# A change to a kernel

A Trainium2 kernel in raw Bass. Each change is traced through the code before it is run; then its result is given, and at the end why.

## The inputs

The reference program's inputs, by name, type and shape:

~~~text
L0_attn_x: float32 [2, 1024, 512]
L0_attn_Wq: float32 [16, 32, 32]
L0_attn_Wdkv: float32 [16, 128, 32]
L0_attn_Wuk: float32 [16, 128, 32]
L0_attn_Wuv: float32 [16, 128, 32]
L0_attn_ln_g: float32 [16, 128]
L0_attn_ln_b: float32 [16, 128]
L0_attn_Wo_h: float32 [16, 32, 32]
L0_attn_Wo: float32 [512, 512]
L0_attn_bo: float32 [512]
L0_ffn_w_gate: float32 [512, 8]
L0_ffn_wi_0: float32 [8, 512, 256]
L0_ffn_wi_1: float32 [8, 512, 256]
L0_ffn_wo: float32 [8, 256, 512]
L0_c: float32 [2, 512]
L0_wmod: float32 [512, 3072]
L1_attn_Wqkv: float32 [512, 1536]
L1_attn_bqkv: float32 [1536]
L1_attn_Wo: float32 [512, 512]
L1_attn_bo: float32 [512]
L1_ffn_W1: float32 [2048, 512]
L1_ffn_W2: float32 [512, 2048]
L1_ffn_W3: float32 [2048, 512]
L1_c: float32 [2, 512]
L1_wmod: float32 [512, 3072]
~~~

## The kernel

This version passes the check below. Parts that the changes do not touch are left out, as marked.

~~~python
from contextlib import ExitStack
import concourse.bass as bass
import numpy as np
from concourse import mybir
P = 128
B, S, D = 2, 1024, 512
TOK = B * S
NT = TOK // P
KC = D // P
H, HD, LAT = 16, 32, 128
HG = P // HD
QB = S // P
QC = 512
NH = S // QC
# ... lines 15 to 23 left out
FR = mybir.dt.float32r
# ... lines 25 to 53 left out
class Modulation:
    SLOTS = 8
    def __init__(self, t, sem):
        self.cT = t.at("cT", [P, 2, KC, B], F32, 128)
        self.sT = t.at("sT", [P, 2 * KC * B], F32, 129)
        self.wide = t.at("mod_wide", [P, 2 * KC, HD], F32, 130)
        self.rows = [t.at(f"mod_rows{layer}", [P, 6, D], F32, (32, 144)[layer]) for layer in range(2)]
        self.pick = t.at("mod_pick", [P, B, P], F32, 143)
        self.masks = t.at("masks", [P, P], F32, 138)
        self.sel = t.at("mod_sel", [P, B], F32, 131)
        self.t1 = t.at("gate_abs", [P, D], F32, 139)
        self.t2 = t.at("gate_sign", [P, D], F32, 141)
        self.ring = [t.at(f"wmod_ring{i}", [P, KC, D], F32, 64 + 8 * i) for i in range(self.SLOTS)]
        self.s_w = [sem(f"mod_w{i}") for i in range(self.SLOTS)]
        self.s_const, self.s_c = sem("mod_const"), sem("mod_c")
        self.s_silu, self.s_pick, self.s_ps = (sem(n) for n in ("mod_silu", "mod_pick", "mod_ps"))
        self.s_ev, self.s_tr, self.s_chain, self.s_out = (
            [sem(f"mod_{n}{layer}") for layer in range(2)] for n in ("ev", "tr", "chain", "out"))
# ... lines 72 to 78 left out
def modulation(nc, t, m, psum, layer, prefetch=None):
    wide, sel = m.wide, m.sel
    cT, sT, t1, t2, masks, ring, s_w, rows, pick = m.cT, m.sT, m.t1, m.t2, m.masks, m.ring, m.s_w, m.rows[layer], m.pick
# ... lines 82 to 89 left out
            def _(sp):
                sp.dma_start(t.const[:, :], t.d_const[:, 0:C_NEG]).then_inc(s_const, 16)
                sp.dma_start(masks[:, :], t.d_const[:, C_NEG:C_TRI]).then_inc(s_const, 16)
                for l in range(2):
                    for b in range(B):
                        src = t.d_c[l][b, :].rearrange("(k p) -> p k", p=P)
                        sp.dma_start(cT[:, l, :, b], src, allow_slow_non_contiguous=True).then_inc(s_c, 16)
                m.load(nc, sp, t, 0)
                prefetch(sp)
                m.load(nc, sp, t, 1)
            @block.scalar
            def _(act):
                act.wait_ge(s_c, 64)
                nc.scalar.activation(sT[:, :], cT[:, :, :, :].rearrange("p l k b -> p (l k b)"),
                                     ACT.Silu).then_inc(s_silu, 1)
# ... lines 105 to 164 left out
class LatentLoads:
    def __init__(self, t, sem):
        self.W = {n: t.at("nat_" + n, [P, H * HD], F32, 144 + 2 * i) for i, n in enumerate(("dkv", "uk", "uv"))}
        self.S2 = {n: t.at("nat_" + n, [P, KC, HD], F32, 150 + i) for i, n in enumerate(("q", "o"))}
        self.lng = t.at("lngT", [P, H], F32, 152)
        self.lnb = t.at("lnbT", [P, H], F32, 153)
        self.s_w = sem("lat_w")
# ... lines 172 to 180 left out
def latent_weights(nc, t, lat, sem, psum):
    W, S2, lng, lnb, s_w = lat.W, lat.S2, lat.lng, lat.lnb, lat.s_w
# ... lines 183 to 193 left out
    with nc.Block() as block:
# ... lines 195 to 217 left out
        def _(dve):
# ... lines 219 to 236 left out
            for i, (n, m) in enumerate(pairs):
                nc.vector.tensor_tensor(blk4(mt[n][:, :]), blk4(psum[2 + i][:, :]), blk, ALU.mult)
                nc.vector.tensor_copy(bdt[m][:, :], psum[4 + i][:, :])
                part = psum[6][:, i * KC * HG:(i + 1) * KC * HG].rearrange("p (g a) -> p g a", a=HG)
# ... lines 241 to 251 left out
def layer_norm(nc, ctx, t, sem, psum, x, h, layer, half, name, loaded=None, save=None, tmp=128, prefetch=None, stats_done=False, saved=None, prepare=None):
# ... lines 253 to 259 left out
    with nc.Block() as block:
        @block.sync
        def _(sp):
            if prefetch is not None:
                prefetch()
            if save is not None:
                sp.dma_start(save, x[:, :, :]).then_inc(s_sv if saved is None else saved, 16)
                if saved is None:
                    sp.wait_ge(s_sv, 16)
# ... lines 269 to 294 left out
        def _(pe):
            for g in range(GR):
                pe.wait_ge(s_xn, g + 1)
                if g >= 2:
                    pe.wait_ge(s_ev, 4 * (g - 1))
                for k in range(KC):
                    for i in range(4):
                        mm = nc.tensor.transpose(psum[4 * (g % 2) + k][:, i * P:(i + 1) * P],
                                                 xn[g % 2][:, i, k * P:(k + 1) * P], t.ident)
                mm.then_inc(s_tr, 1)
        @block.scalar
        def _(act):
            act.wait_ge(s_var, 1)
            nc.scalar.activation(std[:, :], std[:, :], ACT.Sqrt).then_inc(s_std, 1)
            if prepare is not None:
                prepare.high(nc.scalar, 0)
            for g in range(GR):
                act.wait_ge(s_tr, g + 1)
                b = g // NH
                for k in range(KC):
                    at = k * B + b
                    dst = h[:, b, k, (g % NH) * QC:(g % NH + 1) * QC] if half == 0 else h[:, g, k, :]
                    nc.scalar.activation(dst, psum[4 * (g % 2) + k][:, :],
                                         ACT.Identity, scale=t.mod[:, layer, 2 * half + 1, at:at + 1],
                                         bias=t.mod[:, layer, 2 * half, at:at + 1]).then_inc(s_ev, 1)
def latent_keys_values(nc, ctx, t, sem, psum, h, k_all, v_all):
# ... lines 321 to 323 left out
    tmp = [t.at(f"lat_tmp{i}", [P, QC], F32, 144 + 2 * i) for i in range(2)]
    rt = t.at("lat_rt", [P, B * KC, QB, HG], F32, 148)
    s_y, s_prod, s_vt, s_rt, s_rtd, s_wide, s_turn, s_rb, s_kraw, s_mul, s_add, s_v, s_vev = (
        sem(f"lkv_{n}") for n in ("y", "prod", "vt", "rt", "rtd", "wide", "turn", "rb", "kraw", "mul", "add", "v",
# ... lines 328 to 336 left out
    with nc.Block() as block:
# ... lines 338 to 380 left out
        def _(dve):
            for n in range(N):
# ... lines 383 to 386 left out
                nc.vector.tensor_tensor(prod[n % 4][:, :], PY[n % 4][:, :], h[:, b, g, c * QC:(c + 1) * QC],
                                        ALU.mult).then_inc(s_prod, 1)
            dve.wait_ge(s_vt, N)
            nc.vector.tensor_scalar(rt[:, :, :, :].rearrange("p i q a -> p (i q a)"), VT[:, 0:N * SUB * HG], EPS,
                                    None, ALU.add).then_inc(s_rt, 1)
            dve.wait_ge(s_rtd, 1)
            nc.vector.reciprocal(rt[:, :, :, :], rt[:, :, :, :]).then_inc(s_rt, 1)
# ... lines 394 to 402 left out
            for n in range(N):
# ... lines 404 to 408 left out
                nc.vector.tensor_tensor(
# ... lines 410 to 412 left out
                    ALU.mult).then_inc(s_vev, 1)
# ... lines 414 to 417 left out
                nc.vector.tensor_tensor(tmp[n % 2][:, :], PK[n % 2][:, :], turned[n % 2][:, :],
                                        ALU.mult).then_inc(s_mul, 1)
        @block.scalar
        def _(act):
            act.wait_ge(s_rt, 1)
            nc.scalar.activation(rt[:, :, :, :], rt[:, :, :, :], ACT.Sqrt).then_inc(s_rtd, 1)
            for n in range(N):
                act.wait_ge(s_turn, n + 1)
                if n >= 2:
                    act.wait_ge(s_mul, n - 1)
                nc.scalar.activation(turned[n % 2][:, :], PT[n % 2][:, :], ACT.Copy).then_inc(s_rb, 1)
                i, c, _, g = place(n)
                act.wait_ge(s_mul, n + 1)
                nc.scalar.activation(k_all[:, i, c * QC:(c + 1) * QC], tmp[n % 2][:, :], ACT.Identity,
                                     bias=t.kb[:, g:g + 1]).then_inc(s_add, 1)
class QkvLoads:
    def __init__(self, t, sem):
        self.w = t.at("wqkv", [P, 3, KC, D], F32, 128)
        self.bias = t.at("bqkv", [P, 3 * KC], F32, 176)
        self.s_w = sem("qkv_w")
    def load(self, sp, t):
        for part in range(3):
            sp.dma_start(self.w[:, part, :, :],
                         t.d_Wqkv.rearrange("(k p) n -> p k n", p=P)[:, :, part * D:(part + 1) * D]
                         ).then_inc(self.s_w, 16)
        sp.dma_start(self.bias[:, :], t.d_bqkv.rearrange("(c p) -> p c", p=P),
                     allow_slow_non_contiguous=True).then_inc(self.s_w, 16)
def project_qkv(nc, t, ld, sem, psum, h, q_all, k_all, v_all):
    w, bias, s_w = ld.w, ld.bias, ld.s_w
# ... lines 447 to 450 left out
    s_whi, s_wlo, s_hhi, s_hlo, s_ps, s_ev, s_vb = (
# ... lines 452 to 457 left out
    def high(T):
        return here(under_q, T + 1) if T + 1 < GR else here(h_lo, 0)
    with nc.Block() as block:
        @block.tensor
        def _(pe):
            for T in range(GR):
                pe.wait_ge(s_hlo, T + 1)
                hi, lo = high(T), here(h_lo, T)
                for o in range(OUTS):
                    n = T * OUTS + o
                    if T == 0 and o in (0, 1, 2 * KC):
                        pe.wait_ge(s_wlo, (1, 2, 3)[(0, 1, 2 * KC).index(o)])
                    if n >= 8:
                        pe.wait_ge(s_ev, n - 7)
                    for k in range(KC):
                        for r, (a, z) in enumerate(((w_hi, hi), (w_hi, lo), (w_lo, hi))):
                            if o < 2 * KC:
                                part, g = parts[o]
# ... lines 476 to 483 left out
        def _(act):
            act.wait_ge(s_w, 64)
            for T in range(GR):
                if T == GR - 1:
                    act.wait_ge(s_ps, OUTS)
                elif T:
                    act.wait_ge(s_ps, (T - 1) * OUTS + 1)
                nc.scalar.activation(high(T), here(h, T), ACT.Copy).then_inc(s_hhi, 1)
                if T == 0:
                    for part in range(3):
                        nc.scalar.activation(w_hi[:, part, :, :], w[:, part, :, :], ACT.Copy).then_inc(s_whi, 1)
        @block.vector
        def _(dve):
            def low(T):
                dve.wait_ge(s_hhi, T + 1)
                nc.vector.tensor_tensor(here(h_lo, T), here(h, T), high(T).bitcast(F32),
                                        ALU.subtract).then_inc(s_hlo, 1)
            def low_weights(part):
                dve.wait_ge(s_whi, part + 1)
                nc.vector.tensor_tensor(w_lo[:, part, :, :], w[:, part, :, :], w_hi[:, part, :, :].bitcast(F32),
                                        ALU.subtract).then_inc(s_wlo, 1)
            scale = float(HD) ** -0.5
            low(0)
            for part in range(3):
                low_weights(part)
            nc.vector.tensor_copy(t.vb[:, :], bias[:, 2 * KC:3 * KC]).then_inc(s_vb, 1)
            for T in range(GR):
                b, c = divmod(T, NH)
                for o in range(OUTS):
                    n = T * OUTS + o
                    dve.wait_ge(s_ps, n + 1)
                    if o < 2 * KC:
                        part, g = parts[o]
                        nc.vector.tensor_scalar((q_all, k_all)[part][:, b * KC + g, c * QC:(c + 1) * QC],
                                                psum[n % 8][:, :], bias[:, part * KC + g:part * KC + g + 1],
                                                scale if part == 0 else 1.0, ALU.add, ALU.mult).then_inc(s_ev, 1)
                    else:
                        nc.vector.tensor_copy(v_all[:, b * KC:(b + 1) * KC, c * 4 + o - 2 * KC, :],
                                              psum[n % 8][:, :].rearrange("p (g c) -> p g c", g=KC)
                                              ).then_inc(s_ev, 1)
# ... lines 524 to 529 stand in the diff
            [(q, c, a) for q in range(4, QB) for c in range(NH) for a in range(HP)]]
N_S1 = len(S1_UNITS[0]) + len(S1_UNITS[1])
N_S2 = NSTEP * HP
# ... lines 533 to 541 left out
RING = 3
# ... lines 543 to 553 left out
def attention(nc, ctx, t, sem, psum, q_all, k_all, v_all, stack_at, name, o_lo, o_hi, ld):
    TAIL = 128
    qs = [t.at(f"{name}_qs{p}", [P, HP, S], FR, stack_at + 16 * p) for p in range(2)]
    ks = [t.at(f"{name}_ks{p}", [P, HP, S], FR, stack_at + 16 * p + 8) for p in range(2)]
    qh, ql, kh, kl = (t.at(f"{name}_{n}", [P, S], FR, TAIL + 4 * i) for i, n in enumerate(("qh", "ql", "kh", "kl")))
    ve = [t.at(f"{name}_ve{p}", [P, QB, HP, 2 * HD], F32, TAIL + 16 + 4 * p) for p in range(2)]
    pt = [t.at(f"{name}_pt{p}", [P, HP, QC], F32, TAIL + 24 + 4 * p) for p in range(PTS)]
    nm = [t.at(f"{name}_nm{p}", [P, 4, 4, HD], F32, TAIL + 40 + 2 * p) for p in range(2)]
    raw = t.at(f"{name}_raw", [P, 2, N_S1], F32, TAIL + 44)
    neg = t.at(f"{name}_negmax", [P, 2, 4, HP], F32, TAIL + 44.25)
# ... lines 564 to 577 stand in the diff
        return PS1[PLACE[n, what] % RING]
    def item_base(i, p, per):
        return i * (2 * per) + p * per
    with nc.Block() as block:
        @block.sync
        def _(sp):
            def stack(i, p):
                sp.wait_ge(s_split, i * 6 + 6)
                for r, (x, y) in enumerate(((qh, kh), (qh, kl), (ql, kh))):
                    for part, to in ((x, qs[p]), (y, ks[p])):
                        for a in range(HP):
                            src = part[64 * p + HD * a:64 * p + HD * a + HD, :].bitcast(F32)
                            sp.dma_start(to[HD * r:HD * r + HD, a, :].bitcast(F32), src).then_inc(s_st[p], 16)
            def result(i, p):
                sp.wait_ge(s_od, item_base(i, p, NH) + NH)
                for r, dst in enumerate((q_all, k_all)):
                    for a in range(HP):
                        sp.dma_start(dst[64 * p + HD * a:64 * p + HD * a + HD, i, :],
                                     res[p][64 * a + HD * r:64 * a + HD * r + HD, :]).then_inc(s_res[p], 16)
            stack(0, 0)
            stack(0, 1)
            for i in range(1, NI):
# ... lines 600 to 603 left out
            for p in range(2):
                sp.wait_ge(s_st[p], NI * 16 * DMAS)
            ld.load(sp)
            for p in range(2):
# ... lines 608 to 615 stand in the diff
                nc.gpsimd.sem_inc(s_seen, 1)
            def high(i):
                held()
                for x, hi in ((q_all, qh), (k_all, kh)):
                    nc.gpsimd.tensor_copy(hi[:, :], x[:, i, :]).then_inc(s_split, 1)
            def low(i, x, hi, lo, c):
                pool.wait_ge(s_split, i * 6 + 2)
                held()
                part = slice(c * QC, (c + 1) * QC)
                nc.gpsimd.tensor_tensor(lo[:, part], x[:, i, part], hi[:, part].bitcast(F32),
                                        ALU.subtract).then_inc(s_split, 1)
            def select(i, p, s):
                c, tb = STEPS[s]
                at = tb * P - c * QC
                pool.wait_ge(s_exp, item_base(i, p, N_S2) + HP * s + HP)
                held()
# ... lines 632 to 642 stand in the diff
                    at = 64 * p + HD * a
                    ins = nc.gpsimd.tensor_copy(ve[p][:, :, a, 0:HD], v_all[:, i, :, at:at + HD])
# ... lines 645 to 649 left out
            def body(i, first, last):
# ... lines 651 to 655 left out
                if not last:
                    for q in range(2):
                        pool.wait_ge(s_st[q], i * (16 * DMAS) + 16 * DMAS)
                    high(i + 1)
                    for c in range(2):
                        low(i + 1, q_all, qh, ql, c)
                for s in range(8, NSTEP):
                    select(i, 0, s)
# ... lines 664 to 670 stand in the diff
                    pool.wait_ge(s_pv, item_base(i, 1, NSTEP))
                    values(i + 1, 0)
# ... lines 673 to 685 stand in the diff
                j = PLACE[n, what] - RING
                if j >= 0:
# ... lines 688 to 764 left out
            for i in range(1, NI - 1):
                body(i, False, False)
            body(NI - 1, False, True)
            for s in range(NSTEP - LAG, NSTEP):
                pv(NI - 1, 1, s)
        @block.scalar
        def _(act):
            def rows(i, p, hf):
                act.wait_ge(s_mt, item_base(i, p, 2) + hf + 1)
                for a in range(HP):
                    ins = nc.scalar.activation(qs[p][3 * HD:P, a, hf * QC:(hf + 1) * QC],
                                               bank(2 * i + p, f"turn{hf}")[64 + HD * a:64 + HD * a + HD, :], ACT.Copy)
                ins.then_inc(s_row, 1)
            def store(i, p, c):
                act.wait_ge(s_pv, item_base(i, p, NSTEP) + (4, 12)[c])
# ... lines 780 to 796 stand in the diff
                        u = HP * s + a
                        act.wait_ge(s_s2, item_base(i, p, N_S2) + u + 1)
# ... lines 799 to 808 left out
            for x, hi in ((q_all, qh), (k_all, kh)):
                nc.scalar.activation(hi[:, :], x[:, 0, :], ACT.Copy).then_inc(s_split, 1)
# ... lines 811 to 814 left out
            body(0, True, False)
            for i in range(1, NI - 1):
# ... lines 817 to 826 stand in the diff
                units = S1_UNITS[0] + S1_UNITS[1]
                for u in range(u0, u1):
# ... lines 829 to 832 left out
                    if c == q // 4:
                        nc.vector.tensor_tensor_reduce(out=here, in0=here, in1=t.neg_row[:, QC - n:QC], scale=-1.0,
                                                       scalar=3e38, op0=ALU.add, op1=ALU.min,
# ... lines 836 to 839 left out
                    for hf, end in enumerate((8, 24)):
                        if u + 1 == end:
                            parts(i, p, hf)
            def parts(i, p, hf):
# ... lines 844 to 846 left out
                else:
                    m = neg[:, p, :, :]
                    both = raw[:, p, 8:24].rearrange("p (q c a) -> p q c a", c=NH, a=HP)
# ... lines 850 to 852 left out
                    dve.wait_ge(s_mt, item_base(i, p, 2) + hf - 1)
                hi, lo = nm[hf][:, :, 2:4, 0], nm[hf][:, :, 2:4, 1]
# ... lines 855 to 871 stand in the diff
                    part = slice(c * QC, (c + 1) * QC)
                    nc.vector.tensor_tensor(lo[:, part], x[:, 0, part], hi[:, part].bitcast(F32),
                                            ALU.subtract).then_inc(s_split, 1)
# ... lines 875 to 877 left out
            maxima(0, 0, 0, N_AHEAD)
            def body(i, last):
# ... lines 880 to 904 stand in the diff
        self.bo = t.at(f"{name}_bo", [P, D], F32, 144)
        self.s_w, self.s_b, self.s_whi, self.s_wlo, *self.s_x = t.s_proj[layer]
        self.x, self.x_src, self.d_Wo, self.d_bo = x, x_src, d_Wo, d_bo
    def load(self, sp):
        sp.dma_start(self.wo[:, :, :], self.d_Wo.rearrange("(k p) n -> p k n", p=P)).then_inc(self.s_w, 16)
# ... lines 910 to 927 stand in the diff
                                     "add"))
    with nc.Block() as block:
# ... lines 930 to 935 stand in the diff
                late_load(sp)
                sp.wait_ge(s_ps, NT)
                late.load(sp, late.LATE)
        @block.tensor
# ... lines 940 to 950 stand in the diff
                    pe.wait_ge(s_vbb, 2)
                    for k in range(KC):
                        for r, (v, w) in enumerate(((vbb_hi, wo_hi), (vbb_hi, wo_lo), (vbb_lo, wo_hi))):
                            mm = nc.tensor.matmul(psum[4][:, :], v[:, k, :], w[:, k, :],
                                                  start=(k == 0 and r == 0), stop=(k == KC - 1 and r == 2))
                    mm.then_inc(s_bp, 1)
        @block.vector
        def _(dve):
            wide = t.vb[:, :].unsqueeze(2).broadcast_to([P, KC, P])
            nc.vector.tensor_copy(vbb_hi[:, :, :], wide).then_inc(s_vbb, 1)
            dve.wait_ge(s_vbb, 1)
            nc.vector.tensor_tensor(vbb_lo[:, :, :], wide, vbb_hi[:, :, :].bitcast(F32), ALU.subtract).then_inc(s_vbb, 1)
            dve.wait_ge(s_bp, 1)
            dve.wait_ge(s_b, 16)
# ... lines 965 to 974 stand in the diff
                if n >= 3:
                    dve.wait_ge(s_add, n - 2)
                    nc.vector.bn_stats(t.stats[:, n - 3, :], x[:, n - 3, :]).then_inc(s_stats, 1)
# ... lines 978 to 986 stand in the diff
                nc.gpsimd.tensor_tensor(x[:, n, :], x[:, n, :], tmp[n % TMPS][:, :], ALU.add).then_inc(s_add, 1)
class SparseExperts:
# ... lines 989 to 994 left out
    def __init__(self, t, sem, d_wgate, d_wi, d_wo, d_rows, d_outs):
        self.d_wgate, self.d_wi, self.d_wo, self.d_rows, self.d_outs = d_wgate, d_wi, d_wo, d_rows, d_outs
        self.raw = [t.at(f"moe_wi{e}", [P, KC * 2 * M], F32, 64 + 8 * e) for e in range(E)]
        self.lo = t.at("moe_wi_lo", [P, E, KC * 2 * M], FR, 64)
        self.hi = t.at("moe_wi_hi", [P, E, KC * 2 * M], FR, 0)
        self.wg = t.at("rt_wg", [P, KC, HD], F32, self.ROUTE + 12.25)
        self.const = t.at("rt_const", [P, C_END - C_TRI], F32, self.ROUTE + 12.75)
        self.s_saved, self.s_early, self.s_whi, self.s_wlo = (
            sem(f"moe_{n}") for n in ("saved", "early", "whi", "wlo"))
        self.s_wi = [sem(f"moe_wi{i}") for i in range(E)]
        self.d_const = t.d_const
# ... lines 1006 to 1008 left out
    def high(self, act, group):
        for e in self.GROUPS[group]:
            act.wait_ge(self.s_wi[e], 16)
            if e in self.EARLY:
                act.wait_ge(self.s_saved, 16)
            act.activation(self.hi[:, e, :], self.raw[e][:, :], ACT.Copy).then_inc(self.s_whi, 1)
    def low(self, dve, group):
        for e in self.GROUPS[group]:
            dve.wait_ge(self.s_whi, self.ORDER.index(e) + 1)
            dve.tensor_tensor(self.lo[:, e, :], self.raw[e][:, :], self.hi[:, e, :].bitcast(F32),
                              ALU.subtract).then_inc(self.s_wlo, 1)
# ... lines 1020 to 1022 left out
def sparse_experts(nc, t, sem, psum, moe, h, x, d_res):
    W, R = moe.WORK, moe.ROUTE
# ... lines 1025 to 1052 left out
    RING = 4
# ... lines 1054 to 1063 left out
    wo_hi = [t.at(f"moe_wohi{i}", [P, 2, D], FR, W + 32 + 8 * i) for i in range(3)]
# ... lines 1065 to 1074 left out
    (s_xt, s_xhi, s_xlo, s_up, s_act, s_hid, s_ht, s_hhi, s_hlo, s_ohi, s_olo, s_down, s_out) = (
        sem(f"moe_{n}") for n in ("xt", "xhi", "xlo", "up", "act", "hid", "ht", "hhi", "hlo", "ohi", "olo", "down",
                                  "out"))
    s_back, s_sum, s_new, s_add, s_stats = (sem(f"moe_{n}") for n in ("back", "sum", "new", "add", "stats"))
# ... lines 1079 to 1081 left out
    with nc.Block() as block:
        @block.sync
        def _(sp):
# ... lines 1085 to 1099 left out
            for g in range(NT // 4):
                sp.dma_start(x[:, 4 * g:4 * g + 4, :], d_res[:, 4 * g:4 * g + 4, :]).then_inc(s_back, 16)
# ... lines 1102 to 1109 left out
        def _(pe):
# ... lines 1111 to 1146 left out
            def turn(j):
                pe.wait_ge(s_in[j % RING], 16 * (j // RING + 1))
# ... lines 1149 to 1173 left out
            def down(j):
                pe.wait_ge(s_hlo, j + 1)
                pe.wait_ge(s_olo, j + 1)
# ... lines 1177 to 1184 left out
            pe.wait_ge(moe.s_wlo, E)
# ... lines 1186 to 1376 left out
        def _(pool):
            pool.wait_ge(s_table, 1)
            for s in range(2):
                part = slice(s * NT, (s + 1) * NT)
# ... lines 1381 to 1399 left out
class FeedForwardBuffers:
    BLK = 2 * P
    NB = F // BLK
    def __init__(self, t, sem, name, kib):
        self.raw = [t.at(f"{name}_w{i}", [P, 3, KC * self.BLK], F32, kib + 24 * i) for i in range(2)]
        self.lo = [t.at(f"{name}_wlo{i}", [P, 3, KC * self.BLK], FR, kib + 24 * i) for i in range(2)]
        self.hi = [t.at(f"{name}_whi{i}", [P, 3, KC * self.BLK], FR, kib + 24 * i + 12) for i in range(2)]
        self.s_w = [sem(f"{name}_w{i}") for i in range(2)]
# ... lines 1408 to 1412 left out
def feed_forward(nc, ctx, t, sem, psum, h, h_lo, h_hi, x, bufs, sources, layer, name, at0, d_gates=None):
# ... lines 1414 to 1418 left out
    tmp = t.at(f"{name}_tmp", [P, 4, D], F32, at0 + 12)
# ... lines 1420 to 1441 left out
    with nc.Block() as block:
# ... lines 1443 to 1460 left out
        def _(pe):
# ... lines 1462 to 1478 left out
            def down(i, g, c):
                jj, T = divmod(g, GR)
                pe.wait_ge(s_lo, chunk(i, g, c) + 1)
                if T == 0 and c == 0:
                    pe.wait_ge(s_wlo, (i * 2 + jj) * 3 + 3)
# ... lines 1484 to 1504 left out
        def _(act):
            def weights(i, jj, which):
                if which == 0:
                    act.wait_ge(bufs.s_w[jj], i * 48 + 48)
                nc.scalar.activation(bufs.hi[jj][:, which, :], bufs.raw[jj][:, which, :],
                                     ACT.Copy).then_inc(s_whi, 1)
# ... lines 1511 to 1515 left out
            def high(i, g, c):
                act.wait_ge(s_prod if gated else s_mul, chunk(i, g, c) + 1)
                nc.scalar.activation(hid_hi[c][:, :], hid[c][:, :], ACT.Copy).then_inc(s_hi, 1)
# ... lines 1519 to 1528 left out
            for T in range(GR):
                if T == 1:
                    weights(0, 0, 2)
                nc.scalar.activation(h_hi[:, T, :, :], h[:, T, :, :], ACT.Copy).then_inc(s_hh, 1)
            loop(nc.scalar, body)
        @block.vector
        def _(dve):
            def weights(i, jj, which):
                dve.wait_ge(s_whi, (i * 2 + jj) * 3 + which + 1)
                nc.vector.tensor_tensor(bufs.lo[jj][:, which, :], bufs.raw[jj][:, which, :], bufs.hi[jj][:, which, :].bitcast(F32),
                                        ALU.subtract).then_inc(s_wlo, 1)
            def product(i, g, c):
# ... lines 1541 to 1545 left out
                nc.vector.tensor_tensor(here, act_t[c][:, :], UP1[c][:, :], ALU.mult).then_inc(s_mul, 1)
                if gated:
# ... lines 1548 to 1551 left out
                    nc.vector.tensor_tensor(here, here, gb[T][:, :], ALU.mult).then_inc(s_prod, 1)
            def residual(i, g, final=False):
                T = g % GR
                dve.wait_ge(s_down, chunk(i, g, 1) + 1)
                for sub in range(SUB):
# ... lines 1557 to 1559 left out
                    nc.vector.tensor_tensor(tmp[:, sub, :], ACC[sub][:, :], t.gate[:, layer, 1, T // NH, :],
                                            ALU.mult).then_inc(s_tmp, 1)
                for sub in range(SUB):
# ... lines 1563 to 1565 left out
                    nc.vector.tensor_tensor(here, here, tmp[:, sub, :], ALU.add).then_inc(s_xa, 1)
# ... lines 1567 to 1583 left out
            for T in range(GR):
# ... lines 1585 to 1587 left out
                nc.vector.tensor_tensor(h_lo[:, T, :, :], h[:, T, :, :], h_hi[:, T, :, :].bitcast(F32),
                                        ALU.subtract).then_inc(s_h_split, 1)
# ... lines 1590 to 1592 left out
        def _(pool):
            def body(i, first, last):
                for g in range(PER):
                    for c in range(2):
                        pool.wait_ge(s_hi, chunk(i, g, c) + 1)
                        nc.gpsimd.sem_inc(s_seen, 1)
                        nc.gpsimd.tensor_tensor(hid_lo[c][:, :], hid[c][:, :],
                                                hid_hi[c][:, :].bitcast(F32), ALU.subtract).then_inc(s_lo, 1)
            loop(nc.gpsimd, body)
def ffn_weights(nc, ctx, t, sem, psum, wd, nat, s_nat, spare, store):
# ... lines 1603 to 1607 left out
    with nc.Block() as block:
        @block.sync
        def _(sp):
            for m in range(NBL):
                j = order[2 * m] // 2
                sp.wait_ge(s_hev, m + 1)
                sp.wait_ge(s_dev, m + 1)
                sp.dma_start(store[j, :, :, :], wd[:, 2 * j:2 * j + 2, :]).then_inc(s_st, 16)
        @block.tensor
        def _(pe):
            def hadamard(n):
                c = order[n]
                eighth = done[2] + 2 * (c % 8) + (2 if c >= 8 else 1)
                pe.wait_ge(s_bd, eighth)
                if n >= 8:
                    pe.wait_ge(s_dev if c % 2 else s_hev, n // 2 - 3)
                nc.tensor.matmul(psum[n % 8][:, :], t.had, nat[:, c, :], start=True, stop=True).then_inc(s_had, 1)
            for n in range(FC):
                hadamard(n)
        def product(eng, n):
            eng.wait_ge(s_had, n + 1)
            c = order[n]
            if c % 2 == 0:
                nc.scalar.activation(wd[:, c, :], psum[n % 8][:, :], ACT.Copy).then_inc(s_hev, 1)
# ... lines 1632 to 1634 left out
        def _(act):
            for n in range(0, FC, 2):
                product(act, n)
        def butterfly(eng, mine, cols):
            eng.wait_ge(s_nat, 16 * 4)
            for st in range(4):
# ... lines 1641 to 1645 left out
                for a in range(FC // (2 * w)):
                    at = 2 * d * a if st < 3 else a
                    lo, hi = src[:, at:at + w, cols], src[:, at + d:at + d + w, cols]
                    eng.tensor_tensor(dst[:, at:at + w, cols], lo, hi, ALU.add).then_inc(mine, 1)
                    eng.tensor_tensor(dst[:, at + d:at + d + w, cols], lo, hi, ALU.subtract).then_inc(mine, 1)
        @block.vector
        def _(dve):
            butterfly(dve, s_bd, slice(0, D))
            for n in range(1, FC, 2):
                product(dve, n)
# ... lines 1656 to 1658 left out
def build(nc, d, d_const, d_out):
    ctx = ExitStack()
    with ctx:
        t = Shared()
        def sb(name, shape, dt=F32):
            return ctx.enter_context(nc.sbuf_tensor(name, shape, dt))
        sems = ExitStack()
        used = []
        def sem(name):
            used.append(sems.enter_context(nc.semaphore(name)))
            return used[-1]
        t.s_in = [ctx.enter_context(nc.semaphore(f"moe_in{i}")) for i in range(4)]
# ... lines 1671 to 1676 stand in the diff
        t.had = t.const[:, C_HAD:C_HAD + P]
        t.blk4 = t.const[:, C_BLK:C_BLK + P:HD]
        t.neg_row = sb("neg_row", [P, QC], BF16)
        t.avg = sb("avg", [P, P])
        t.mod = sb("mod", [P, 2, 4, KC * B])
        t.gate = sb("gate", [P, 2, 2, B, D])
# ... lines 1683 to 1689 left out
        def at(name, shape, dt, kib):
            return nc.alloc_sbuf_tensor_at(name, shape, dt, offset=base + int(kib * 1024))
        t.at = at
# ... lines 1693 to 1698 left out
        d_x = d["L0_attn_x"].rearrange("b (n p) d -> p (b n) d", p=P)
        d_res = nc.dram_tensor("x_mid", [P, NT, D], F32, kind="Internal").ap()
        d_rows = nc.dram_tensor("token_rows", [TOK, D], F32, kind="Internal").ap()
        d_outs = nc.dram_tensor("pair_outs", [2 * TOK + 2 * P, D], F32, kind="Internal").ap()
# ... lines 1703 to 1709 left out
                def _(sp):
                    sp.dma_start(d_y, x[:, :, :]).then_inc(s, 16)
                    sp.wait_ge(s, 16)
# ... lines 1713 to 1715 left out
            def _(dve):
                nc.vector.memset(t.eps[:, :], EPS).then_inc(s_eps, 1)
                dve.wait_ge(s_eps, 1)
# ... lines 1719 to 1723 left out
                def _(sp):
                    sp.sem_clear(range(numbers[0], numbers[-1] + 1))
# ... lines 1726 to 1728 left out
        h = region("h_l0a", 32, [P, B, KC, S])
# ... lines 1730 to 1733 left out
        def first_loads(sp):
            lat.load(sp, t)
            load_x(sp, x, d_x, s_x)
        modulation(nc, t, mod, psum, 0, prefetch=first_loads)
        latent_weights(nc, t, lat, sem, psum)
        layer_norm(nc, ctx, t, sem, psum, x, h, 0, 0, "ln0a", loaded=s_x, tmp=144)
        modulation(nc, t, mod, psum, 1)
        k_all = region("k_l0", 64, [P, B * KC, S])
        v_all = region("v_l0", 96, [P, B * KC, QB, P])
# ... lines 1743 to 1750 stand in the diff
        output_projection(nc, ctx, t, sem, psum, o_lo, o_hi, ld, 0, "op0", late=moe, late_load=lambda sp: moe.load(sp, moe.EARLY))
        h = region("h_l0b", 128, [P, NT // 4, KC, QC])
        layer_norm(nc, ctx, t, sem, psum, x, h, 0, 1, "ln0b", tmp=160, stats_done=True, save=d_res, saved=moe.s_saved,
                   prefetch=lambda: moe.early(nc.sync), prepare=moe)
        sparse_experts(nc, t, sem, psum, moe, h, x, d_res)
        renew()
        h = region("h_l1a", 32, [P, B, KC, S])
        qkv = QkvLoads(t, sem)
        layer_norm(nc, ctx, t, sem, psum, x, h, 1, 0, "ln1a", save=d_res, tmp=64, stats_done=True,
                   prefetch=lambda: qkv.load(nc.sync, t))
        q_all, k_all = region("q_l1", 0, [P, B * KC, S]), region("k_l1", 64, [P, B * KC, S])
# ... lines 1762 to 1769 stand in the diff
            for j in range(4):
                sp.dma_start(nat[:, 4 * j:4 * j + 4, :], d["L1_ffn_W2"][:, 4 * j:4 * j + 4, :]).then_inc(s_nat, 16)
        output_projection(nc, ctx, t, sem, psum, o_lo, o_hi, ld, 1, "op1", load_w2)
        wd, spare = region("ffn_wd", 96, [P, FC, D]), region("ffn_spare", 128, [P, FC, D])
        blocks = [d["L1_ffn_W1"], d["L1_ffn_W3"],
                  nc.dram_tensor("ffn_down", [F // (2 * P), P, 2, D], F32, kind="Internal").ap()]
        stored = ffn_weights(nc, ctx, t, sem, psum, wd, nat, s_nat, spare, blocks[2])
        h = region("h_l1b", 0, [P, NT // 4, KC, QC])
        h_lo, h_hi = (at(f"h_l1b_{n}", [P, NT // 4, KC, QC], FR, kib) for n, kib in (("lo", 0), ("hi", 64)))
# ... lines 1779 to 1785 left out
        layer_norm(nc, ctx, t, sem, psum, x, h, 1, 1, "ln1b", tmp=64, stats_done=True, prefetch=first_blocks)
        feed_forward(nc, ctx, t, sem, psum, h, h_lo, h_hi, x, bufs, hidden_block, 1, "ffn", 144)
        finish(x)
_INS = ["L0_attn_x", "L0_attn_Wq", "L0_attn_Wdkv", "L0_attn_Wuk", "L0_attn_Wuv", "L0_attn_ln_g", "L0_attn_ln_b",
        "L0_attn_Wo_h", "L0_attn_Wo", "L0_attn_bo", "L0_ffn_w_gate", "L0_ffn_wi", "L0_ffn_wo",
# ... lines 1791 to 1825 left out
~~~

## The check

Each version is built for the chip and then run in the instruction-level simulator with its race detector on. The run must end, and the outputs must be finite and agree with the reference within bounds. A version can fail by a data race, a semaphore race, a deadlock, NaN or inf, wrong values, a read of memory that it has not written, or a refusal by the build. The simulator fills memory that was never written with NaN and refuses most reads of bytes that still belong to an earlier tile.

## Change 1, to the kernel above

~~~diff
--- before.py
+++ after.py
@@ -524,6 +524,9 @@
                     if o == 2 and T + 1 < GR:
                         low(T + 1)
 HP = 2
+NI = B * KC
+CUT = 2
+PIECE = QC // CUT
 STEPS = [(c, tb) for c in range(NH) for tb in range(4 * c + 4)]
 NSTEP = len(STEPS)
 S1_UNITS = [[(q, 0, a) for q in range(4) for a in range(HP)],
@@ -564,14 +567,10 @@
     res = [t.at(f"{name}_res{p}", [P, S], F32, TAIL + 44.5 + 4 * p) for p in range(2)]
     PS1, PS2, POD = (psum[0], psum[1], psum[7]), psum[2:5], psum[5:7]
     s_st = [sem(f"{name}_stack{p}") for p in range(2)]
-    s_res = [sem(f"{name}_res{p}") for p in range(2)]
+    s_res, s_inv, s_div, s_ohi, s_olo = ld.s_res, ld.s_inv, ld.s_div, ld.s_ohi, ld.s_olo
     (s_seen, s_split, s_ve, s_init, s_s1, s_max, s_nm, s_mt, s_row, s_s2, s_exp, s_sel, s_pv, s_od, s_nch) = (sem(f"{name}_{n}") for n in (
          "seen", "split", "ve", "init", "s1", "max", "nm", "mt", "row", "s2", "exp", "sel", "pv", "od", "nch"))
-    s_inv, s_div, s_ohi, s_olo = (sem(f"{name}_{n}") for n in ("inv", "div", "ohi", "olo"))
-    NI = B * KC
     DMAS = 12
-    CUT = 2
-    PIECE = QC // CUT
     ORDER = ring_order(2 * NI - 1)
     PLACE = {what: j for j, what in enumerate(ORDER)}
     def bank(n, what):
@@ -608,8 +607,6 @@
                 result(NI - 1, p)
             sp.wait_ge(s_s2, NI * 2 * N_S2)
             ld.load_x(sp)
-            for p in range(2):
-                sp.wait_ge(s_res[p], NI * 4 * 16)
         @block.gpsimd
         def _(pool):
             def held():
@@ -632,11 +629,6 @@
                 here = pt[s % PTS][:, :, at:at + P]
                 nc.gpsimd.affine_select(here, here, pattern=[[0, HP], [1, P]], compare_op=ALU.is_ge, fill=0.0,
                                         base=0, channel_multiplier=-1).then_inc(s_sel, 1)
-            def low_part(i, c):
-                pool.wait_ge(s_ohi, i * NH + c + 1)
-                part = slice(c * QC, (c + 1) * QC)
-                nc.gpsimd.tensor_tensor(o_lo[:, i, part], q_all[:, i, part], o_hi[:, i, part].bitcast(F32),
-                                        ALU.subtract).then_inc(s_olo, 1)
             def values(i, p):
                 held()
                 for a in range(HP):
@@ -664,7 +656,7 @@
                     if not last and s < 10:
                         low(i + 1, k_all, kh, kl, s - 8)
                 if i >= 2:
-                    low_part(i - 2, 1)
+                    ld.low_part(nc.gpsimd, i - 2, 1)
                 for s in range(4):
                     select(i, 1, s)
                 if not last:
@@ -673,13 +665,11 @@
                 for s in range(8, NSTEP):
                     select(i, 1, s)
                 if i >= 1:
-                    low_part(i - 1, 0)
+                    ld.low_part(nc.gpsimd, i - 1, 0)
             body(0, True, False)
             for i in range(1, NI - 1):
                 body(i, False, False)
             body(NI - 1, False, True)
-            low_part(NI - 2, 1)
-            low_part(NI - 1, 0)
         @block.tensor
         def _(pe):
             def bank_free(n, what):
@@ -780,17 +770,13 @@
                 if c == 0 and not (isinstance(i, int) and i == 0):
                     act.wait_ge(s_res[p], i * 64)
                 nc.scalar.activation(res[p][:, c * QC:(c + 1) * QC], POD[c][:, :], ACT.Copy).then_inc(s_od, 1)
-            def high_part(i, c):
-                act.wait_ge(s_div, (i * NH + c + 1) * CUT)
-                part = slice(c * QC, (c + 1) * QC)
-                nc.scalar.activation(o_hi[:, i, part], q_all[:, i, part], ACT.Copy).then_inc(s_ohi, 1)
             def item(i, p, prev, nxt):
                 for s, (c, tb) in enumerate(STEPS):
                     at = max(0, tb * P - c * QC)
                     if s == 9 and p == 0 and i >= 2:
-                        high_part(i - 2, 1)
+                        ld.high_part(nc.scalar, i - 2, 1)
                     if s == 9 and p == 1 and i >= 1:
-                        high_part(i - 1, 0)
+                        ld.high_part(nc.scalar, i - 1, 0)
                     if s >= PTS or prev is not None:
                         act.wait_ge(s_pv, item_base(i, p, NSTEP) + s - PTS + 1)
                     for a in range(HP):
@@ -817,10 +803,6 @@
                 body(i, False, False)
             body(NI - 1, False, True)
             store(NI - 1, 1, 1)
-            ld.high(nc.scalar)
-            high_part(NI - 2, 1)
-            for c in range(NH):
-                high_part(NI - 1, c)
         @block.vector
         def _(dve):
             def maxima(i, p, u0, u1):
@@ -855,17 +837,6 @@
                 nc.vector.tensor_copy(hi.bitcast(FR), m).then_inc(s_nch, 1)
                 dve.wait_ge(s_nch, item_base(i, p, 3) + (1, 3)[hf])
                 nc.vector.tensor_tensor(lo, m, hi, ALU.subtract).then_inc(s_nm, 1)
-            def share(i, c):
-                for p in range(2):
-                    dve.wait_ge(s_res[p], (i + 1) * 64)
-                for u in range(CUT):
-                    part = slice(c * QC + u * PIECE, c * QC + (u + 1) * PIECE)
-                    nc.vector.reciprocal(k_all[:, i, part], k_all[:, i, part]).then_inc(s_inv, 1)
-                for u in range(CUT):
-                    part = slice(c * QC + u * PIECE, c * QC + (u + 1) * PIECE)
-                    dve.wait_ge(s_inv, (i * NH + c) * CUT + u + 1)
-                    nc.vector.tensor_tensor(q_all[:, i, part], q_all[:, i, part], k_all[:, i, part],
-                                            ALU.mult).then_inc(s_div, 1)
             dve.wait_ge(s_split, 2)
             for x, hi, lo in ((q_all, qh, ql), (k_all, kh, kl)):
                 for c in range(2):
@@ -880,25 +851,21 @@
                 for it, nxt in (((i, 0), (i, 1)), ((i, 1), None if last else (i + 1, 0))):
                     maxima(*it, N_AHEAD, N_S1)
                     if it[1] == 0 and i >= 2:
-                        share(i - 2, 1)
+                        ld.share(nc.vector, i - 2, 1)
                     if it[1] == 1 and i >= 1:
-                        share(i - 1, 0)
+                        ld.share(nc.vector, i - 1, 0)
                     if nxt is not None:
                         maxima(*nxt, 0, N_AHEAD)
             body(0, False)
             for i in range(1, NI - 1):
                 body(i, False)
             body(NI - 1, True)
-            ld.low(nc.vector)
-            share(NI - 2, 1)
-            share(NI - 1, 0)
-            share(NI - 1, 1)
-            dve.wait_ge(s_ohi, NI * NH)
-            part = slice(QC, 2 * QC)
-            nc.vector.tensor_tensor(o_lo[:, NI - 1, part], q_all[:, NI - 1, part], o_hi[:, NI - 1, part].bitcast(F32),
-                                    ALU.subtract).then_inc(s_olo, 1)
+            ld.split(nc.vector)
+            ld.share(nc.vector, NI - 2, 1)
 class ProjectionLoads:
-    def __init__(self, t, name, layer, d_Wo, d_bo, x, x_src):
+    def __init__(self, t, name, layer, d_Wo, d_bo, x, x_src, o, o_lo, o_hi, den):
+        self.o, self.o_lo, self.o_hi, self.den = o, o_lo, o_hi, den
+        self.s_inv, self.s_div, self.s_ohi, self.s_olo, *self.s_res = t.s_share[layer]
         self.wo = t.at(f"{name}_wo", [P, KC, D], F32, 128)
         self.wo_lo = t.at(f"{name}_wo_lo", [P, KC, D], FR, 128)
         self.wo_hi = t.at(f"{name}_wo_hi", [P, KC, D], FR, 136)
@@ -910,18 +877,38 @@
     def load_x(self, sp):
         for g in range(NT // 4):
             sp.dma_start(self.x[:, 4 * g:4 * g + 4, :], self.x_src[:, 4 * g:4 * g + 4, :]).then_inc(self.s_x[g], 16)
-    def high(self, act):
-        act.wait_ge(self.s_w, 16)
-        act.activation(self.wo_hi[:, :, :], self.wo[:, :, :], ACT.Copy).then_inc(self.s_whi, 1)
-    def low(self, dve):
+    def split(self, dve):
+        dve.wait_ge(self.s_w, 16)
+        dve.tensor_copy(self.wo_hi[:, :, :], self.wo[:, :, :]).then_inc(self.s_whi, 1)
         dve.wait_ge(self.s_whi, 1)
         dve.tensor_tensor(self.wo_lo[:, :, :], self.wo[:, :, :], self.wo_hi[:, :, :].bitcast(F32),
                           ALU.subtract).then_inc(self.s_wlo, 1)
+    def share(self, dve, i, c):
+        for p in range(2):
+            dve.wait_ge(self.s_res[p], (i + 1) * 64)
+        for u in range(CUT):
+            part = slice(c * QC + u * PIECE, c * QC + (u + 1) * PIECE)
+            dve.reciprocal(self.den[:, i, part], self.den[:, i, part]).then_inc(self.s_inv, 1)
+        for u in range(CUT):
+            part = slice(c * QC + u * PIECE, c * QC + (u + 1) * PIECE)
+            dve.wait_ge(self.s_inv, (i * NH + c) * CUT + u + 1)
+            dve.tensor_tensor(self.o[:, i, part], self.o[:, i, part], self.den[:, i, part],
+                              ALU.mult).then_inc(self.s_div, 1)
+    def high_part(self, act, i, c):
+        act.wait_ge(self.s_div, (i * NH + c + 1) * CUT)
+        part = slice(c * QC, (c + 1) * QC)
+        act.activation(self.o_hi[:, i, part], self.o[:, i, part], ACT.Copy).then_inc(self.s_ohi, 1)
+    def low_part(self, pool, i, c):
+        pool.wait_ge(self.s_ohi, i * NH + c + 1)
+        part = slice(c * QC, (c + 1) * QC)
+        pool.tensor_tensor(self.o_lo[:, i, part], self.o[:, i, part], self.o_hi[:, i, part].bitcast(F32),
+                           ALU.subtract).then_inc(self.s_olo, 1)
 def output_projection(nc, ctx, t, sem, psum, o_lo, o_hi, ld, layer, name, prefetch=None, late=None, late_load=None):
     bo, x, s_b, s_x, wo_hi, wo_lo = ld.bo, ld.x, ld.s_b, ld.s_x, ld.wo_hi, ld.wo_lo
     shift = t.at(f"{name}_shift", [P, D], F32, 170)
     vbb_hi, vbb_lo = (t.at(f"{name}_vbb_{n}", [P, KC, P], FR, 172 + 2 * i) for i, n in enumerate(("hi", "lo")))
     TMPS = 4
+    RING = psum[0:4] + psum[5:8]
     tmp = [t.at(f"{name}_tmp{i}", [P, D], F32, 152 + 2 * i) for i in range(TMPS)]
     s_stats, s_vbb, s_bp, s_shift, s_ps, s_sum, s_tmp, s_add = (
         sem(f"{name}_{n}") for n in ("stats", "vbb", "bp", "shift", "ps", "sum", "tmp",
@@ -930,6 +917,7 @@
         @block.sync
         def _(sp):
             sp.dma_start(bo[:, :], ld.d_bo.rearrange("(o n) -> o n", o=1).broadcast_to([P, D])).then_inc(s_b, 16)
+            sp.wait_ge(ld.s_div, NI * NH * CUT)
             if prefetch is not None:
                 prefetch(sp)
             if late is not None:
@@ -940,11 +928,16 @@
         def _(pe):
             for n in range(NT):
                 b, q = divmod(n, QB)
-                if n >= 4:
-                    pe.wait_ge(s_sum, n - 3)
+                if n == 0:
+                    pe.wait_ge(ld.s_wlo, 1)
+                    pe.wait_ge(ld.s_olo, (NI - 1) * NH - 1)
+                if b == B - 1 and q % 4 == 0:
+                    pe.wait_ge(ld.s_olo, (NI - 1) * NH + q // 4 + 1)
+                if n >= len(RING):
+                    pe.wait_ge(s_sum, n - len(RING) + 1)
                 for k in range(KC):
                     for r, (o, w) in enumerate(((o_hi, wo_hi), (o_hi, wo_lo), (o_lo, wo_hi))):
-                        mm = nc.tensor.matmul(psum[n % 4][:, :], o[:, b * KC + k, q * P:(q + 1) * P], w[:, k, :],
+                        mm = nc.tensor.matmul(RING[n % len(RING)][:, :], o[:, b * KC + k, q * P:(q + 1) * P], w[:, k, :],
                                               start=(k == 0 and r == 0), stop=(k == KC - 1 and r == 2))
                 mm.then_inc(s_ps, 1)
                 if n == 0:
@@ -965,10 +958,13 @@
             nc.vector.tensor_tensor(shift[:, :], psum[4][:, :], bo[:, :], ALU.add).then_inc(s_shift, 1)
             dve.wait_ge(s_shift, 1)
             for n in range(NT):
+                if n in (1, 3):
+                    ld.share(nc.vector, NI - 1, n // 2)
                 dve.wait_ge(s_ps, n + 1)
                 if n >= TMPS:
                     dve.wait_ge(s_add, n - TMPS + 1)
-                nc.vector.tensor_tensor(tmp[n % TMPS][:, :], psum[n % 4][:, :], shift[:, :], ALU.add).then_inc(s_sum, 1)
+                nc.vector.tensor_tensor(tmp[n % TMPS][:, :], RING[n % len(RING)][:, :], shift[:, :],
+                                        ALU.add).then_inc(s_sum, 1)
                 dve.wait_ge(s_sum, n + 1)
                 nc.vector.tensor_tensor(tmp[n % TMPS][:, :], tmp[n % TMPS][:, :], t.gate[:, layer, 0, n // QB, :],
                                         ALU.mult).then_inc(s_tmp, 1)
@@ -978,9 +974,17 @@
             dve.wait_ge(s_add, NT)
             for n in range(NT - 3, NT):
                 nc.vector.bn_stats(t.stats[:, n, :], x[:, n, :]).then_inc(s_stats, 1)
+        @block.scalar
+        def _(act):
+            ld.high_part(nc.scalar, NI - 2, 1)
+            for c in range(NH):
+                ld.high_part(nc.scalar, NI - 1, c)
         @block.gpsimd
         def _(pool):
+            ld.low_part(nc.gpsimd, NI - 2, 1)
             for n in range(NT):
+                if n in (3, 5):
+                    ld.low_part(nc.gpsimd, NI - 1, n // 5)
                 if n % 4 == 0:
                     pool.wait_ge(s_x[n // 4], 16)
                 pool.wait_ge(s_tmp, n + 1)
@@ -1671,6 +1675,8 @@
         t.s_st = [ctx.enter_context(nc.semaphore(f"moe_st{i}")) for i in range(2)]
         t.s_proj = [[ctx.enter_context(nc.semaphore(f"proj{layer}_{n}"))
                      for n in ("w", "b", "whi", "wlo", *(f"x{g}" for g in range(NT // 4)))] for layer in range(2)]
+        t.s_share = [[ctx.enter_context(nc.semaphore(f"share{layer}_{n}"))
+                      for n in ("inv", "div", "ohi", "olo", "res0", "res1")] for layer in range(2)]
         psum = [ctx.enter_context(nc.psum_tensor(f"bank{i}", [P, QC], F32)) for i in range(8)]
         t.const = sb("const", [P, C_NEG])
         t.ident, t.blk = t.const[:, C_ID:C_ID + P], t.const[:, C_BLK:C_BLK + P]
@@ -1743,8 +1749,8 @@
         latent_keys_values(nc, ctx, t, sem, psum, h, k_all, v_all)
         q_all = h[:, :, :, :].rearrange("p b k s -> p (b k) s")
         x = region("x_l0b", 0, [P, NT, D])
-        ld = ProjectionLoads(t, "op0", 0, d["L0_attn_Wo"], d["L0_attn_bo"], x, d_x)
         o_lo, o_hi = at("o_lo_l0", [P, B * KC, S], FR, 32), at("o_hi_l0", [P, B * KC, S], FR, 96)
+        ld = ProjectionLoads(t, "op0", 0, d["L0_attn_Wo"], d["L0_attn_bo"], x, d_x, q_all, o_lo, o_hi, k_all)
         attention(nc, ctx, t, sem, psum, q_all, k_all, v_all, 0, "at0", o_lo, o_hi, ld)
         renew()
         moe = SparseExperts(t, sem, d["L0_ffn_w_gate"], d["L0_ffn_wi"], d["L0_ffn_wo"], d_rows, d_outs)
@@ -1762,8 +1768,8 @@
         v_all = region("v_l1", 96, [P, B * KC, QB, P])
         project_qkv(nc, t, qkv, sem, psum, h, q_all, k_all, v_all)
         x = region("x_l1b", 32, [P, NT, D])
-        ld = ProjectionLoads(t, "op1", 1, d["L1_attn_Wo"], d["L1_attn_bo"], x, d_res)
         o_lo, o_hi = at("o_lo_l1", [P, B * KC, S], FR, 0), at("o_hi_l1", [P, B * KC, S], FR, 96)
+        ld = ProjectionLoads(t, "op1", 1, d["L1_attn_Wo"], d["L1_attn_bo"], x, d_res, q_all, o_lo, o_hi, k_all)
         attention(nc, ctx, t, sem, psum, q_all, k_all, v_all, 32, "at1", o_lo, o_hi, ld)
         nat, s_nat = region("ffn_nat", 64, [P, FC, D]), sem("ffn_nat_loaded")
         def load_w2(sp):
~~~

### Trace

1. The hunks in order.
- `NI`, `CUT` and `PIECE` become module constants (8, 2, 256).
- `attention` takes `s_res`, `s_inv`, `s_div`, `s_ohi` and `s_olo` from `ld`.
- SP's closing waits on `s_res` are removed.
- Pool's `low_part` moves to `ld`, and its last two calls leave the block.
- Activation's `high_part` moves to `ld`; its tail and `ld.high` leave.
- Vector's `share` moves to `ld`; its tail becomes `ld.split` and `share(NI-2, 1)`.
- `ProjectionLoads` gains the moved methods and `split`.
- `output_projection` gets a seven-bank `RING`, an SP wait on `s_div`, PE waits on `s_wlo` and `s_olo`, two shares on Vector, three high parts on Activation and three low parts on Pool.
- `build` adds `t.s_share` and passes the new operands.

2. Constants and names. B=2 and KC=4 give NI=8; NH=2, so `s_div` ends at 8*2*2=32 and `s_olo` at 16. `t.s_share` has six names per layer, and the unpacking takes four plus `*self.s_res`, a list of two. The list is made before either `ProjectionLoads`, and `o_lo` and `o_hi` now precede `ld`. Layers use separate semaphores taken from `ctx`, so the `used` list does not hold them. These close.

3. Do the counts still name the same parts? Vector, Activation and Pool visit parts in the order (0,0), (0,1), (1,0), ... Body 1 does (0,0); bodies 2 to 7 each do (i-2,1) then (i-1,0). That makes 1+12=13 parts, through (6,0). `share(6,1)` brings `s_div` to 28. In the next block Activation does (6,1), (7,0), (7,1), waiting on `s_div` at 28, 30 and 32. Pool waits on `s_ohi` at 14, 15 and 16. Each count has one ordered source, and the counts close.

4. Does PE read only finished `o_lo`? At n=0 it waits for `(NI-1)*NH-1` = 13. Tiles 0 to 7 use items 0 to 3, covered by the first eight parts. At n=8 the wait is 15, covering (4..7, 0); at n=12 it is 16. `s_wlo` orders the weights. The first-half and second-half column ranges match q//4. Closed.

5. Can the new block deadlock? Vector shares (7,0) before consuming tile 1 and (7,1) before tile 3. Pool does low (7,0) before add 3 and (7,1) before add 5. PE at n=7 waits `s_sum` 1, and at n=8 `s_sum` 2 with `s_olo` 15. Vector at n=4 waits `s_add` 1, which Pool can deliver before needing part (7,0). Activation needs only Vector's shares. SP's wait for 32 depends on no SP work below it except `bo`, which is issued above. No cycle appears.

6. PSUM. `RING` is banks 0 to 3 and 5 to 7; bias uses bank 4. Tile 7 reuses bank 0 after `s_sum` 1, tile 8 bank 1 after `s_sum` 2, tile 15 bank 1 after `s_sum` 9. The previous reader has incremented `s_sum` in each case. Each group starts with k=0 and r=0 in its own bank. Closed.

7. Aliases of `k_all`. It lies at 64 to 96 KiB and is still `den` in the new block. Layer 1's `nat` and layer 0's expert loads from 64 KiB upward could overwrite it. `sp.wait_ge(ld.s_div, NI * NH * CUT)` stands before both; the last multiply posts increment 32, after reading `den`. `o_lo` lies on `q_all`, byte for byte, but Pool waits for `s_ohi`, so Activation's read is done. Which experts are EARLY is left out and not judged.

8. `split` now uses a Vector `tensor_copy` from SBUF F32 to an FR tile, the type of conversion `vbb_hi` already has. Its self-wait on `s_whi` covers the same-engine read that the Trainium skill, on the VectorE page, says the DRAIN does not make safe. Closed.

9. The removed SP lines waited for `NI * 4 * 16` = 512 on both `s_res`. What else waited for that? The removed `share(NI-1, 0)` and `share(NI-1, 1)` in the attention block, with `(i + 1) * 64` = 512. After the change the attention block's highest wait is `share(6,1)`: 7*64=448. `store` for item 7 also waits only `i * 64` = 448. So the four-plus-four... the count per p is two destinations times two heads, four DMAs of 16, 64 per item; item 7's four DMAs per p have no completion wait inside the block.

10. Who next touches their bytes? Their destinations in `q_all` and `k_all` are next used by `share(7, c)`, which waits 512 in the projection block; that side closes. Their source is `res[p]`, at TAIL+44.5+4p with S*4 = 4 KiB: `res[0]` is 172.5 to 176.5 KiB, `res[1]` is 176.5 to 180.5.

The projection block places `shift` at 170 to 172, `vbb_hi` at 172 to 174 and `vbb_lo` at 174 to 176 (KC*P*4 = 2 KiB each). Both `vbb` tiles lie on `res[0]`, by 1.5 and 2 KiB.

11. Is the write ordered behind the DMA read? Vector's first instruction in the projection block is `nc.vector.tensor_copy(vbb_hi[:, :, :], wide).then_inc(s_vbb, 1)`, with no wait, and `vbb_lo` follows after `s_vbb` 1 only. The wait for `s_res[0]` at 512 is inside `if n in (1, 3): ld.share(...)`, later on the same queue.

Could SP's `sp.wait_ge(s_s2, NI * 2 * N_S2)` stand in? It counts score matmuls and says nothing of the result DMA. The issue of `result(7, 0)` precedes the end of the block, but the Trainium skill on DMA says data has landed only once the full semaphore increment arrives; a block end or `sem_clear` on SP is an issue-side event. The kernel itself keeps `load_x` DMAs in flight across this boundary, with `s_x` waited for in the next block. Some lines of `renew` are left out, but those printed show only the clear.

So the read of `res[0]` by item 7's DMAs and the writes of `vbb_hi` and `vbb_lo` have no edge between them, in both layers. In time, `result(7, 0)` is issued once `store(7, 0, 1)` is done, while the p=1 half still runs, so values would usually survive; the missing order is still there for a race detector.

12. Other reuse of `res`: `res[1]` begins at 176.5, above `vbb_lo`. `tmp` at 152 to 160 and `bo` at 144 lie outside both. Only `res[0]` is exposed.

13. Ranking. Counts, banks, waits and `k_all` reuse hold. The one fault is the unwaited read of `res[0]` against the first Vector writes of the projection, present on every schedule as a missing order. The forecast is a data race in layer 0's output projection; the residual doubt is whether an unprinted line or the end of a block orders those DMAs.

Verdict before the run: it fails with a data race (chance of passing: 21 in 100).

### Result

The version failed with a data race.

~~~text
RaceCondition: Single-core race (core 0)
WRITE(op0_vbb_hi_6923) without proper synchronization with prior op READ(at0_res0_1327) that updates share0_res0 to 464, but this WRITE only waited on share0_res0 >= 448. The prior op is SDMA packets on HWDGE queue of SP (qSPDynamicHW) engines 0,1,2,3,4,5,6,7,8,9,10,11,12,13,14,15 (#278 on engine 0).
Prior Instruction I-1628 :  SP DMACopy wait:S[at0_od]>=30 out=[dt.float32@h_l0a_67_set+7168:[[8192, 32], [1, 1024]]] in=[dt.float32@at0_res0_1327_set:[[1024, 32], [1, 1024]]] queue=qSPDynamicHW mode=Copy oob_is_err=True cce_op=AluOpType.bypass single_packet=False ant_dge_precooked=False  update:S[share0_res0]+=16
Current Instruction I-7165 : DVE TensorCopy out=[dt.float32r@op0_vbb_hi_6923_set:[[512, 128], [1, 512]]] in=[dt.float32@vb_set:[[4, 128], [1, 4], [0, 128]]]  update:S[op0_vbb]++1
~~~

## Trying a fix

Step 11 found it: `share0_res0` to 464 is item 7's first result DMA, while Vector's write of `op0_vbb_hi` had waited only 448. A repair can supply 512 before that write; one wait in `output_projection` serves both layers and covers `vbb_lo` by queue order.

~~~diff
--- before.py
+++ after.py
@@ -951,4 +951,5 @@
         def _(dve):
             wide = t.vb[:, :].unsqueeze(2).broadcast_to([P, KC, P])
+            dve.wait_ge(ld.s_res[0], NI * 64)
             nc.vector.tensor_copy(vbb_hi[:, :, :], wide).then_inc(s_vbb, 1)
             dve.wait_ge(s_vbb, 1)
~~~

Eight items of four DMAs at 16 each give 512, so the wait covers every read of `res[0]`. SP has issued those DMAs in the attention block, without needing this Vector code, so no cycle arises. `res[1]` starts above `vbb_lo` and needs nothing here. The remaining risk is a second fault hidden by the first, perhaps in bank reuse or left-out lines; the printed counts show none. Chance of passing: 87 in 100.

The patched version passed the check.

The run confirms that the wait for 512 closes the reported race, and the simulator reports no second fault; the patched version was not run on a chip. It cures the fault: item 7's `res[0]` reads land before Vector overwrites the bytes. It gives up the overlap of the bias tiles' preparation with those DMAs. Putting back SP's closing wait for `s_res[0]` alone is another possible place; it was not run, and it orders Vector's write only if the end of the block holds Vector until SP has passed that wait.

## Why change 1 failed

The rule is from the Trainium skill's DMA page: only the full semaphore increment shows that a DMA is done, so a compute engine's write over its source must be ordered after that. Before the change Vector's last shares in the attention block, which wait for 512 ahead of these writes on the same queue, supplied that order; SP's closing `sp.wait_ge(s_res[p], NI * 4 * 16)` waited for the same count. A chip lacks that order too and could copy overwritten bytes; corruption is possible rather than certain.

The trace in hindsight. The forecast was right. Steps 9 to 11 decided it, and they hold. Recounted: 13 parts in the attention body, `s_div` 28 after `share(6, 1)`, PE waits of 13, 15 and 16, overlaps of 1.5 and 2 KiB.

Step 7 left the EARLY experts open, and step 11 rested partly on unprinted lines of `renew` and on the meaning of a block's end. The failing run settles that nothing there orders these DMAs in layer 0. The patched version passes through both layers, which closes the remaining doubts for the simulator only; whether layer 1's same overlap would have been reported by itself was not run.

To carry over. When a change moves or drops the last completion wait of a DMA out of a block, find every later use of that DMA's destination and every later write over its source bytes. Check that each is ordered after the full count, by its own wait or through an engine that waited. A later packet of the same ring that overwrites the source needs no such wait, since its write comes after the earlier packet's read.
